# A change to a kernel

A Trainium2 kernel in raw Bass. Each change is traced through the code before it is run; then its result is given, and at the end why.

## The kernel

This version passes the check below. Parts that the changes do not touch are left out, as marked.

~~~python
from contextlib import ExitStack
from dataclasses import dataclass, field
import concourse.bass as bass
from concourse import mybir
F32 = mybir.dt.float32
BF16 = mybir.dt.bfloat16
I32 = mybir.dt.int32
ALU = mybir.AluOpType
ACT = mybir.ActivationFunctionType
AX_X = mybir.AxisListType.X
DVE = mybir.EngineType.DVE
ACTIVATION = mybir.EngineType.Activation
P = 128
CHUNKS = 4
GROUP = CHUNKS * P
WINDOW = 64
# ... lines 17 to 37 left out
SETS = 3
CODE_SETS = 5
EDGE_SLOTS = 4
SUPERS, CAP = 8, 28
# ... lines 42 to 48 stand in the diff
@dataclass
class Pass:
# ... lines 51 to 65 left out
def gnn_kernel(nc, x, src, dst, edge_attr, edge_weight, W1, b1, W2, b2,
               mlp_w1, mlp_b1, mlp_w2, mlp_b2, lin1_w, lin2_w, lin2_b, lin_w, lin_b, out):
    N, F = x.shape
# ... lines 69 to 72 left out
    NC = NG * CHUNKS
# ... lines 74 to 76 left out
    NB = -(-N // P)
# ... lines 78 to 86 left out
    PT = SUPERS * CAP
    PG = PT // CHUNKS
# ... lines 89 to 119 left out
        for i, part in enumerate(spread(TILE_CHUNKS, slots)):
            plan.onehots[start + i] = [(number * TILE_CHUNKS + q, BUILT[number], q) for q in part]
    def place_product(plan, order, start, slots):
        for i, part in enumerate(spread(NB, slots)):
# ... lines 124 to 152 left out
        before = None
# ... lines 154 to 206 left out
    def last_packed(j):
        done = [h for h in range(PG + 1) if h == PG
                or packed_edge(CHUNKS * h) * N / E - SLACK >= (j + 1) * P]
        return min(done)
    PACKED_UPDATES, PACKED_TAIL = {}, []
    at = -1
    for j in range(NB):
        at = max(at + 1, last_packed(j))
        if at < PG:
# ... lines 216 to 221 stand in the diff
        def psum(name, shape):
            return ctx.enter_context(nc.psum_tensor(name, shape, F32))
        def sem(name):
            return ctx.enter_context(nc.semaphore(name))
# ... lines 226 to 231 stand in the diff
        z_nodes = sb("z_nodes", [P, NB, F], stack=early_x)
        W1_sb = sb("W1_sb", [P, H], stack=early_x)
        W2_sb = sb("W2_sb", [P, HM, F], stack=early_x)
        W1_T = sb("W1_T", [P, HM, P], stack=early_x)
        b1_cols = sb("b1_cols", [P, HM, P], stack=early_x)
        early_x.close()
        late_x = ExitStack()
        attr_T = sb("attr_T", [R, 3, GROUP], stack=late_x)
        hidden_T = sb("hidden_T", [P, 2, CHUNKS, P], stack=late_x)
        mlp_w1_sb = sb("mlp_w1_sb", [R, P], stack=late_x)
        mlp_w2_sb = sb("mlp_w2_sb", [P, F], stack=late_x)
        mlp_b1_col = sb("mlp_b1_col", [P, 1], stack=late_x)
        mlp_b2_all = sb("mlp_b2_all", [3, F], stack=late_x)
        b2_split = sb("b2_split", [3, 2, F], BF16, stack=late_x)
        b2_pick = sb("b2_pick", [3, F], stack=late_x)
        b2_parts = sb("b2_parts", [3, F], BF16, stack=late_x)
        b2_ones = sb("b2_ones", [3, P], BF16, stack=late_x)
        lin2_sb = sb("lin2_sb", [P, F], stack=late_x)
# ... lines 250 to 257 stand in the diff
        packed_T = sb("packed_T", [RF, 2, WIDE])
        early = ExitStack()
# ... lines 260 to 305 left out
        inv_count = sb("inv_count", [P, NB])
# ... lines 307 to 315 left out
        z_T = sb("z_T", [P, SETS, P])
        z_row = sb("z_row", [P, SETS, P])
        h2_T = sb("h2_T", [P, SETS, P])
        row_out = sb("row_out", [P, SETS, F])
        x_in = sb("x_in", [P, SETS, F])
        stats2 = sb("stats2", [P, SETS, 6])
        mv2 = sb("mv2", [P, SETS, 2])
        std2 = sb("std2", [P, SETS])
        rstd2 = sb("rstd2", [P, SETS])
        ident = sb("ident", [P, P])
        triangle = sb("triangle", [P, P], BF16)
        ones_b = sb("ones_b", [P, 2], BF16)
        ones = sb("ones", [P, P])
# ... lines 329 to 331 left out
        W12 = sb("W12", [P, F])
        b12_all = sb("b12_all", [P, F])
# ... lines 334 to 339 stand in the diff
        part_i = src_idx[:].rearrange("p g k -> p (g k)")
        iota_lo_i = ring[:].rearrange("p s k f -> p (s k f)").bitcast(I32).rearrange(
# ... lines 342 to 346 left out
        iota_i = z_row[:].rearrange("p s f -> p (s f)")[:, 0:CHUNKS * WINDOW].bitcast(I32)
        step_up, step_over = h2_T[:, 0, :], h2_T[:, 1, :]
        active = table_in[:].rearrange("p s b f -> p (s b f)").bitcast(BF16)[:, 0:NC]
        junk = x_in[:].rearrange("p s f -> p (s f)").bitcast(BF16)
# ... lines 351 to 353 left out
        low_row = row_out[0:1].rearrange("p s f -> p (s f)")[:, 0:NG]
        low_row_i = low_row.bitcast(I32)
        ps_banks = psum("ps_banks", [P, 5, 512])
        ps_count, ps_window = ps_banks[:, 0:4, :], ps_banks[:, 4, 0:WINDOW]
        ps_agg = ps_banks[:, 3:5, :]
        ps_product = psum("ps_product", [P, 512])
        ps_node = psum("ps_node", [P, 512])
        ps_pack = psum("ps_pack", [P, 512])
# ... lines 362 to 404 left out
        table_ready = sem("table_ready")
# ... lines 406 to 411 stand in the diff
        W12_done = sem("W12_done")
        W12_ready = sem("W12_ready")
# ... lines 414 to 441 left out
        flushed = [None] + [sem(f"flushed_{c}") for c in (1, 2, 3)]
# ... lines 443 to 454 left out
        z_ready = [None] + [sem(f"z_ready_{c}") for c in (1, 2, 3)]
        row_ready = [None] + [sem(f"row_ready_{c}") for c in (1, 2, 3)]
        table_stored = sem("table_stored")
        row_stored = [sem(f"row_stored_{b}") for b in range(SETS)]
        x_block = [sem(f"x_block_{b}") for b in range(SETS)]
        mid_stored = [sem(f"mid_stored_{b}") for b in range(SETS)]
# ... lines 461 to 470 left out
        z_row_ready = sem("z_row_ready")
# ... lines 472 to 480 stand in the diff
        v_added = sem("v_added")
        def wait(eng, semaphore, count):
            if not (isinstance(count, int) and count <= 0):
                eng.wait_ge(semaphore, count)
        def hold(eng):
            eng.sem_inc(held, 1)
        def in_set(b):
            return len(range(b, NB, SETS))
        def wait_stored(eng, c):
            for b in range(SETS):
                eng.wait_ge(row_stored[b], 16 * in_set(b) * (c - 1))
        def wait_row_free(eng, c, j):
            b = j % SETS
            wait(eng, row_stored[b], 16 * (in_set(b) * (c - 1) + j // SETS))
# ... lines 495 to 502 left out
        def node_bank(i):
            return ps_count[:, i, :]
        def start_bank(q):
# ... lines 506 to 511 stand in the diff
            eng.wait_ge(flag_ready, 1)
# ... lines 513 to 523 left out
        def _(sp):
# ... lines 525 to 536 left out
                sp.dma_start(to[HALF - 1:HALF, 1, 0:TAIL], row(of[E - TAIL:E])).then_inc(loaded, 16)
            for i in range(PARTS):
# ... lines 539 to 544 stand in the diff
                               (mlp_b2_all[:], mlp_b2.partition_broadcast(3))):
                    sp.dma_start(to, of).then_inc(late_loaded, 16)
                for to, of in ((mlp_b1_col[:], mlp_b1), (lin2_b_col[:], lin2_b)):
                    sp.dma_start(to, column(of), allow_slow_non_contiguous=True).then_inc(late_loaded, 16)
            def store_row(c, j):
                sp.wait_ge(row_ready[c], j + 1)
                n = LAST_ROWS if c == 3 and j == NB - 1 else P
                to = (None, table[2], table[3], out)[c]
                sp.dma_start(to[j * P:j * P + n, :], row_out[0:n, j % SETS, :]
                             ).then_inc(row_stored[j % SETS], 16)
            def load_x(c, j):
                b = j % SETS
                if c == 2:
                    wait(sp, mid_stored[b], 16 * (j // SETS))
                    n = LAST_ROWS if j == NB - 1 else P
                    sp.dma_start(x_in[0:n, b, :], x[j * P:j * P + n, :]).then_inc(x_block[b], 16)
                else:
# ... lines 562 to 567 stand in the diff
            def load_attr(q):
                s = q % EDGE_SLOTS
# ... lines 570 to 603 left out
            def load_attr_T(h):
                s = h % 3
# ... lines 606 to 612 stand in the diff
                    if c == 2:
                        sp.wait_ge(block_used[1], NB * len(KEPT))
                        for b in range(2):
# ... lines 616 to 621 stand in the diff
                            load_table(b)
                    for n in range(SLOT_COUNT[c]):
# ... lines 624 to 635 left out
                        if c == 1 and n - 1 in plan.updates:
                            store_row(1, plan.updates[n - 1])
# ... lines 638 to 651 left out
                    if c == 1:
                        left = [plan.updates[SLOT_COUNT[1] - 1]] if SLOT_COUNT[1] - 1 in plan.updates else []
                        for j in left + plan.tail:
                            store_row(1, j)
                    else:
                        first = NB - len(plan.tail)
                        for j in range(first - 1, NB):
                            if j >= first and j + 1 < NB:
                                load_x(2, j + 1)
                            store_mid(j)
                            store_row(2, j)
                load_x(3, 0)
                for h in range(PG):
                    if h + 2 < PG:
                        load_attr_T(h + 2)
                    if h in PACKED_UPDATES:
                        j = PACKED_UPDATES[h]
                        if j + 1 < NB:
                            load_x(3, j + 1)
# ... lines 671 to 683 stand in the diff
                    store_row(1, j)
                for j in range(NB):
                    load_x(2, j)
                    store_mid(j)
                    store_row(2, j)
# ... lines 689 to 712 left out
            def link(ins):
                chain[0] += 1
                ins.then_inc(pool_chain, 1)
                pool.wait_ge(pool_chain, chain[0])
# ... lines 717 to 822 left out
        def _(act):
# ... lines 824 to 846 left out
            nc.scalar.copy(iota_lo[:], iota_lo_i).then_inc(hist_iota, 1)
            act.wait_ge(weight_T_ready, 2)
            halves(ps_count, angle).then_inc(weight_copied, 1)
# ... lines 850 to 858 left out
            for b in range(NB):
                last = nc.scalar.activation(scratch[:, b, :], nodes[:, b, :], ACT.Square,
                                            bias=minus_mean[:, b:b + 1], accum_out=var[:, b:b + 1])
            last.then_inc(act_chain, 1)
            act.wait_ge(act_chain, 2)
            nc.scalar.activation(std[:], var[:], ACT.Sqrt, bias=eps_col[:, 0:1], scale=1.0 / F
# ... lines 865 to 871 left out
            for q in range(-(-NB // 4)):
                act.wait_ge(table_turned, q + 1)
                n = min(4, NB - 4 * q) * P
                nc.scalar.copy(acc[:, 4 * q * P:4 * q * P + n], start_bank(q)[:, 0:n]
                               ).then_inc(start_ready, 1)
            act.wait_ge(angle_ready, 1)
            nc.scalar.activation(angle[:], angle[:], ACT.Sin, bias=half_pi[:, 0:1],
                                 scale=-6.283185307179586).then_inc(sin_ready, 1)
            act.wait_ge(params_loaded, PARAMS)
            act.wait_ge(W1_turned, 1)
# ... lines 882 to 888 stand in the diff
                    act.wait_ge(block_used[2], NB * (PLAN[2].tiles.index(BUILT[number - 1]) + 1))
# ... lines 890 to 892 left out
                nc.scalar.copy(adjacency[:, b, :, CLEAR:COLS],
                               zeros[:, 0:COLS - CLEAR].unsqueeze(1).to_broadcast([P, 2 * HIGH, COLS - CLEAR])
                               ).then_inc(cleared, 1)
            def chunk_columns(chunks):
                if not chunks:
                    return []
                tile, first = chunks[0][1:]
                at = tile * TILE_CHUNKS + first
                _, columns = nc.values_load_multi_w_load_instructions(
                    chunk_at[0:1, at:at + len(chunks)], engines=[ACTIVATION], min_val=0, max_val=COLS - SPAN,
                    skip_runtime_bounds_check_because="the fast path has been tested for it")
                return columns
# ... lines 905 to 920 left out
            def split_high(c, b):
# ... lines 922 to 924 left out
                nc.scalar.copy(parts[0], source).then_inc(high_ready, 1)
            def split_middle(c, b):
                source, parts = half_blocks(c, b)
                act.wait_ge(rest_ready, SPLITS * (c - 1) + b + 1)
                nc.scalar.copy(parts[1], source).then_inc(middle_ready, 1)
# ... lines 930 to 940 left out
            def pack_out(q):
# ... lines 942 to 948 left out
                for k in range(CHUNKS):
                    wait(act, packed_out, q * CHUNKS + k)
                    nc.scalar.copy(packed_T[:, run % 2, bass.ds(at[k], WINDOW)],
                                   ps_pack[0:RF, k * WINDOW:(k + 1) * WINDOW]).then_inc(packed_out, 1)
            def node_2(j, part, bank):
                b = j % SETS
                if part == 0:
                    act.wait_ge(var2_ready, j + 1)
                    nc.scalar.activation(std2[:, b:b + 1], mv2[:, b, 1:2], ACT.Sqrt, bias=eps_col[:, 0:1]
# ... lines 958 to 961 left out
                if part == 2:
# ... lines 963 to 976 stand in the diff
                nc.scalar.activation(hidden_T[:, slot, :, :], bank.rearrange("p (k e) -> p k e", k=CHUNKS),
                                     ACT.Silu, bias=mlp_b1_col[:, 0:1]).then_inc(hidden_ready, 1)
            def fast_path():
                act.wait_ge(early_done, 1)
# ... lines 981 to 1030 left out
                if last in PLAN[2].updates:
                    for part in range(3):
                        node_2(PLAN[2].updates[last], part, ps_node)
# ... lines 1034 to 1037 left out
                silu(0, 0, hidden_bank(0))
                for h in range(PG):
# ... lines 1040 to 1053 stand in the diff
                    for part in range(3):
                        node_2(j, part, ps_node)
                act.wait_ge(late_loaded, LATE)
                def body(i):
                    for s in range(SLOTS):
                        g = SLOTS * i + s
                        wait(act, edge_turned, g + 1)
                        nc.scalar.copy(attr_T[:, s % 2, :], ps_product[0:R, :]).then_inc(edge_T_ready, 1)
# ... lines 1062 to 1069 stand in the diff
            vec = nc.vector
            chain = [0]
            def link(ins):
                chain[0] += 1
                ins.then_inc(dve_chain, 1)
                dve.wait_ge(dve_chain, chain[0])
# ... lines 1076 to 1080 left out
            vec.memset(ones[:], 1.0)
# ... lines 1082 to 1117 left out
            vec.tensor_tensor_scan(sum_row[:, 1:NC + 1], ones[0:1, 0:1].to_broadcast([1, NC]), total_row, 0.0,
                                   ALU.mult, ALU.add).then_inc(sums_ready, 1)
# ... lines 1120 to 1138 left out
            vec.tensor_scalar(degree[:], inv_count[:], 1.0, None, ALU.add).then_inc(degree_ready, 1)
            dve.wait_ge(root_ready, 1)
            link(vec.reciprocal(dinv[:], dinv[:]))
            dve.wait_ge(std_ready, 1)
            link(vec.reciprocal(row_scale[:], std[:]))
            link(vec.tensor_tensor(row_scale[:], row_scale[:], dinv[:], ALU.mult))
            dve.wait_ge(z_nodes_ready, 1)
            for i in range(PARTS):
                zi = z_nodes[:, i * BP:(i + 1) * BP, :]
                vec.scalar_tensor_tensor(
                    out=zi, in0=zi, scalar=0.0,
                    in1=row_scale[:, i * BP:(i + 1) * BP].unsqueeze(2).to_broadcast([P, BP, F]),
                    op0=ALU.max, op1=ALU.mult).then_inc(table_ready, 1)
            dve.wait_ge(disorder_summed, 1)
            link(vec.tensor_reduce(wrong[:], ps_pack[0:1, NB:NB + 2], AX_X, ALU.add))
            link(vec.tensor_scalar(wrong[:], wrong[:], 0.0, None, ALU.is_equal))
            dve.wait_ge(slack_ready, 1)
            link(vec.tensor_reduce(excess[:], slack[:], AX_X, ALU.max))
            link(vec.scalar_tensor_tensor(out=fast[:], in0=excess[:], scalar=0.0, in1=wrong[:],
# ... lines 1158 to 1164 stand in the diff
            def tiled(v):
                return v.rearrange("p (t c) -> p t c", c=TILE_CHUNKS)
# ... lines 1167 to 1172 left out
            link(vec.tensor_scalar(code_f, code_T[:], float(SPAN), float(CODE_ONE), ALU.mult, ALU.add))
            dve.wait_ge(chunk_bases_spread, 1)
            link(vec.tensor_tensor(tiled(column), of_tiles(fields[:, 0, 0:NC]), tiled(ps_node[:, 0:NT]), ALU.subtract))
            inner = tiled(column)[:, :, 0:TILE_CHUNKS - 1]
            link(vec.tensor_tensor(shared, of_tiles(fields[:, 0, 0:NC])[:, :, 0:TILE_CHUNKS - 1],
                                   ps_product[:, 0:NT - TILES].rearrange("p (t c) -> p t c", t=TILES), ALU.is_equal))
            link(vec.scalar_tensor_tensor(out=shared, in0=inner, scalar=float(1 - SPAN), in1=shared,
                                          op0=ALU.add, op1=ALU.mult))
            link(vec.tensor_tensor(inner, inner, shared, ALU.subtract))
            link(vec.tensor_tensor(code_f, code_f, column, ALU.add))
            link(vec.tensor_copy(code_T[:], code_f))
            link(vec.tensor_scalar(code_T[:], code_T[:], 16, None, ALU.logical_shift_left))
            first = of_tiles(fields[0:1, 0, 0:NC])
            vec.tensor_tensor(tiled(chunk_at[:]), first, first[:, :, 0:1].to_broadcast([1, TILES, TILE_CHUNKS]),
                              ALU.subtract)
            vec.tensor_copy(tile_at[:].unsqueeze(2), first[:, :, 0:1]).then_inc(codes_ready, 1)
# ... lines 1189 to 1198 left out
            vec.scalar_tensor_tensor(out=angle[:], in0=angle[:], scalar=-1.0, in1=angle[:],
                                     op0=ALU.mult, op1=ALU.max).then_inc(angle_ready, 1)
# ... lines 1201 to 1208 left out
            dve.wait_ge(W12_ready, 1)
            dve.wait_ge(start_ready, -(-NB // 4))
            dve.sem_inc(early_done, 1)
# ... lines 1212 to 1264 left out
            def read_packed(run):
# ... lines 1266 to 1268 left out
                vec.tensor_copy(packed_base[:], ps_pack[:, 128:128 + CAP]).then_inc(packed_bases, 1)
# ... lines 1270 to 1275 left out
            def columns(j):
                return acc[:, j * P:(j + 1) * P]
            def node_1(j, part, bank):
                b = j % SETS
                if part == 0:
                    wait_acc()
                    vec.tensor_scalar(z_T[:, b, :], columns(j), 1.0, None, ALU.mult).then_inc(z_ready[1], 1)
                if part == 1:
                    dve.wait_ge(y_done, j + 1)
                    vec.scalar_tensor_tensor(out=z_row[:, b, :], in0=bank[:, 0:F], scalar=dinv[:, j:j + 1],
                                             in1=b12_all[:], op0=ALU.mult, op1=ALU.add).then_inc(z_scaled, 1)
                    wait_row_free(dve, 1, j)
                    dve.wait_ge(z_scaled, j + 1)
                    vec.tensor_scalar(row_out[:, b, :], z_row[:, b, :], dinv[:, j:j + 1], None, ALU.mult
                                      ).then_inc(row_ready[1], 1)
# ... lines 1291 to 1293 left out
            def node_2(j, part, bank):
                b = j % SETS
                zb, xb = z_row[:, b, :], x_in[:, b, :]
                if part == 0:
                    wait_acc()
                    vec.tensor_scalar(z_T[:, b, :], columns(j), 1.0, None, ALU.mult).then_inc(z_ready[2], 1)
                    dve.wait_ge(z_ready[2], j + 1)
                    acc_done(vec.tensor_scalar(columns(j), zeros[:], 1.0, None, ALU.mult), acc_reset[2], j + 1)
                if part == 1:
                    dve.wait_ge(turned, j + 1)
                    wait(dve, z_turned, j - SETS + 1)
                    vec.scalar_tensor_tensor(out=zb, in0=bank[:, 0:F], scalar=dinv[:, j:j + 1], in1=b2_all[:],
                                             op0=ALU.mult, op1=ALU.add).then_inc(z_summed, 1)
                    dve.wait_ge(z_summed, 2 * j + 1)
                    dve.wait_ge(x_block[b], 16 * (j // SETS + 1))
                    vec.tensor_tensor(xb, xb, zb, ALU.add).then_inc(z_summed, 1)
# ... lines 1310 to 1313 left out
                if part == 2:
                    dve.wait_ge(std2_ready, j + 1)
                    vec.reciprocal(rstd2[:, b:b + 1], std2[:, b:b + 1]).then_inc(rstd2_ready, 1)
# ... lines 1317 to 1338 stand in the diff
                dve.wait_ge(late_loaded, LATE)
                high, middle = b2_split[:, 0, :], b2_split[:, 1, :]
# ... lines 1341 to 1345 left out
                link(vec.tensor_scalar(b2_pick[:], high, ident[0:3, 0:1], None, ALU.mult))
                link(vec.scalar_tensor_tensor(out=b2_pick[:], in0=middle, scalar=ident[0:3, 1:2], in1=b2_pick[:],
                                              op0=ALU.mult, op1=ALU.add))
                vec.scalar_tensor_tensor(out=b2_parts[:], in0=mlp_b2_all[:], scalar=ident[0:3, 2:3], in1=b2_pick[:],
                                         op0=ALU.mult, op1=ALU.add).then_inc(bias_ready, 1)
            def fast_path():
# ... lines 1352 to 1409 left out
                def packed_message(h):
# ... lines 1411 to 1413 left out
                    for k in range(CHUNKS):
                        last = vec.scalar_tensor_tensor(
                            out=ring[:, s, k, :], in0=ps_filter[:, h % 2, k * P:(k + 1) * P],
                            scalar=packed_cut[:, CHUNKS * h + k:CHUNKS * h + k + 1], in1=ring[:, s, k, :],
                            op0=ALU.mult, op1=ALU.mult)
                    last.then_inc(message_ready, 1)
                def packed_flush(h):
                    _, at = nc.values_load_multi_w_load_instructions(
                        packed_base_i[0:1, CHUNKS * h:CHUNKS * (h + 1)], engines=[DVE], min_val=0, max_val=N - 1,
                        skip_runtime_bounds_check_because="a packed tile's first dst is a node")
                    dve.wait_ge(summed[3], h + 1)
                    for k in range(CHUNKS):
                        wait_acc()
                        to = acc[:, bass.ds(at[k], WINDOW)]
                        acc_done(vec.tensor_tensor(to, to, ps_agg[:, h % 2, k * WINDOW:(k + 1) * WINDOW], ALU.add),
                                 flushed[3], CHUNKS * h + k + 1)
                dve.wait_ge(late_loaded, LATE)
# ... lines 1431 to 1450 stand in the diff
                chain[0] = links_before
# ... lines 1452 to 1456 left out
                def message(i, s):
# ... lines 1458 to 1460 left out
                    for k in range(CHUNKS):
                        last = vec.scalar_tensor_tensor(
                            out=ring[:, s, k, :], in0=ps_filter[:, s % 2, k * P:(k + 1) * P],
                            scalar=fields[:, 2, bass.ds(g * CHUNKS + k, 1)],
                            in1=ring[:, s, k, :], op0=ALU.mult, op1=ALU.mult)
                    last.then_inc(message_ready, 1)
                def general_windows(c, g, s):
                    wait(dve, window_moved, g * (NW + 1) + (c - 1) * NG * (NW + 1))
                    vec.tensor_copy(iota_w[:], iota_f[:]).then_inc(window_moved, 1)
                    with dve.Fori(0, NW) as w:
# ... lines 1471 to 1478 left out
                        vec.tensor_tensor(to, to, ps_agg[:, s % 2, 0:WINDOW], ALU.add).then_inc(flushed[c], 1)
                        vec.tensor_scalar(iota_w[:], iota_w[:], float(WINDOW), None, ALU.add
                                          ).then_inc(window_moved, 1)
                for c in (1, 2, 3):
# ... lines 1483 to 1491 left out
                                stage_indices(c, g + SLOTS, s)
# ... lines 1493 to 1500 stand in the diff
                            else:
                                (node_1, node_2)[c - 1](j, part, ps_node)
# ... lines 1503 to 1506 left out
        def _(pe):
            mm, turn = nc.tensor.matmul, nc.tensor.transpose
            def rows_turned(tile, ps, semaphore):
                for t in range(2):
                    for k in range(CHUNKS):
                        last = turn(ps[:, t, k * HALF:(k + 1) * HALF], tile[:, t, k * P:(k + 1) * P],
                                    ident[0:HALF, 0:HALF])
# ... lines 1514 to 1526 left out
            first = fields[0:1, 0, 0:NC]
# ... lines 1528 to 1551 left out
            mm(ps_pack[0:1, NB:NB + 2], ones[:, 0:1], disorder[:], start=True, stop=True).then_inc(disorder_summed, 1)
# ... lines 1553 to 1560 left out
            for b in range(NB):
# ... lines 1562 to 1566 left out
                last = turn(start_bank(q)[:, b % 4 * P:(b % 4 + 1) * P], z_nodes[:, b, :], ident[:])
# ... lines 1568 to 1570 left out
            for lo, hi, ps in ((0, 512, ps_count[:, 0, :]), (512, NC, ps_count[:, 1, 0:NC - 512])):
                last = mm(ps, triangle[:], active[:, lo:hi], start=True, stop=True)
# ... lines 1573 to 1575 left out
            for m in range(HM):
                last = turn(ps_node[:, m * P:(m + 1) * P], W1_sb[:, m * P:(m + 1) * P], ident[:])
            last.then_inc(W1_turned, 1)
            pe.wait_ge(W1_T_ready, 1)
            pe.wait_ge(b1_ready, 1)
            for ps, left in ((ps_product[:, 0:F], W1_T), (ps_product[:, F:2 * F], b1_cols)):
# ... lines 1582 to 1587 stand in the diff
                pe.wait_ge(gathered[s], rows_gathered(c, n))
                wait(pe, flushed[c], n)
                for k in range(CHUNKS):
                    last = mm(ps_window, ring[:, s, k, :], onehot[:, n % 2, k, :],
                              start=(k == 0), stop=(k == CHUNKS - 1))
                last.then_inc(summed[c], 1)
            def count_chunk(m, tile, q):
# ... lines 1595 to 1598 left out
                for half in range(2):
                    last = mm(chunk_banks(m)[:, half, :], left(m),
                              code_onehot[:, m % CODE_SETS, half * HIGH * SPAN:(half + 1) * HIGH * SPAN],
                              start=True, stop=(q == 0))
                for half in range(2) if q else ():
                    shared = code_onehot[:, (m - 1) % CODE_SETS, half * HIGH * SPAN:(half + 1) * HIGH * SPAN]
                    last = mm(chunk_banks(m)[:, half, :].rearrange("p (b n) -> p b n", n=SPAN)[:, :, 0], left(m - 1),
# ... lines 1606 to 1640 left out
            def node_1(j, part, bank):
                b = j % SETS
                if part == 0:
                    pe.wait_ge(z_ready[1], j + 1)
                    if bank is ps_node:
                        wait(pe, acc_reset[1], j)
                    mm(bank[:, 0:F], z_T[:, b, :], W12[:], start=True, stop=True).then_inc(y_done, 1)
                if part == 1:
                    pe.wait_ge(row_ready[1], j + 1)
                    turn(bank[:, P:2 * P], row_out[:, b, :], ident[:]).then_inc(y_T_done, 1)
            def node_2(j, part, bank):
                b = j % SETS
                if part == 0:
                    pe.wait_ge(z_ready[2], j + 1)
                    if bank is ps_node:
                        wait(pe, row_ready[2], j)
                    turn(bank[:, 0:P], z_T[:, b, :], ident[:]).then_inc(turned, 1)
                if part == 1:
                    pe.wait_ge(z_row_ready, j + 1)
                    turn(bank[:, P:2 * P], z_row[:, b, :], ident[:]).then_inc(z_turned, 1)
# ... lines 1661 to 1678 stand in the diff
                   b2_parts[:].unsqueeze(1).to_broadcast([3, CHUNKS, F]), start=True, stop=False)
                wait(pe, hidden_ready, g + 1)
                for k in range(CHUNKS):
                    last = mm(ps_filter[:, slot, k * P:(k + 1) * P], hidden_T[:, slot, k, :],
                              mlp_w2_sb[:], start=False, stop=(k == CHUNKS - 1))
                last.then_inc(filter_ready, 1)
            def fast_path():
                pe.wait_ge(early_done, 1)
                for c in (1, 2):
                    plan = PLAN[c]
                    node = (node_1, node_2)[c - 1]
                    if c == 2:
                        pe.wait_ge(flushed[1], SLOT_COUNT[1])
# ... lines 1692 to 1736 left out
                def hidden(h):
                    pe.wait_ge(attr_T_loaded[h % 3], 16 * (h // 3 + 1))
                    wait(pe, hidden_ready, h - 1)
                    mm(hidden_bank(h), mlp_w1_sb[:], attr_T[:, h % 3, :], start=True, stop=True).then_inc(hidden_done, 1)
                def sum_packed(h):
                    pe.wait_ge(message_ready, h + 1)
                    pe.wait_ge(onehot_ready[3], h + 1)
                    wait(pe, flushed[3], CHUNKS * (h - 1))
                    for k in range(CHUNKS):
                        last = mm(ps_agg[:, h % 2, k * WINDOW:(k + 1) * WINDOW], ring[:, h % SLOTS, k, :],
                                  onehot[:, h % 2, k, :], start=True, stop=True)
                    last.then_inc(summed[3], 1)
                pe.wait_ge(bias_ready, 1)
                pe.wait_ge(tile_added[2], TILES)
                pe.wait_ge(flushed[2], SLOT_COUNT[2])
                pe.wait_ge(packed_read, SUPERS)
                def unused_products(bank, count):
                    for _ in range(count):
                        mm(ps_agg[:, bank, 0:COLS], table_parts[:, 0, 0, :], adjacency[:, 0, 0, :],
                           start=True, stop=True)
                hidden(0)
# ... lines 1758 to 1784 stand in the diff
                for c in (1, 2, 3):
                    if c == 3:
                        pe.wait_ge(bias_ready, 1)
                    def body(i):
                        for s in range(SLOTS):
                            g = SLOTS * i + s
                            if c == 3:
# ... lines 1792 to 1797 left out
                                for k in range(CHUNKS):
                                    last = turn(ps_product[0:R, k * P:(k + 1) * P], edge_in[:, s, k, 0:R], ident[:])
# ... lines 1800 to 1802 left out
                                mm(ps_pack[:], mlp_w1_sb[:], attr_T[:, s % 2, :], start=True, stop=True
# ... lines 1804 to 1809 left out
                            with pe.Fori(0, NW) as w:
                                wait(pe, onehot_ready[c], g * NW + w + 1)
                                for k in range(CHUNKS):
                                    last = mm(ps_agg[:, s % 2, 0:WINDOW], ring[:, s, k, :], onehot[:, s % 2, k, :],
                                              start=(k == 0), stop=(k == CHUNKS - 1))
# ... lines 1815 to 1822 stand in the diff
                            else:
                                (node_1, node_2)[c - 1](j, part, ps_node)
# ... lines 1825 to 1828 left out
def kernel(**inputs):
# ... lines 1830 to 1835 left out
    for name in _INS:
        a = _np.ascontiguousarray(inputs[name])
        arrays[f"in_{name}_dram"] = a
        args.append(nc.dram_tensor(f"in_{name}_dram", a.shape, _mybir.dt.from_np(a.dtype), kind="ExternalInput").ap())
# ... lines 1840 to 1844 left out
~~~

## The check

Each version is built for the chip and then run in the instruction-level simulator with its race detector on. The run must end, and the outputs must be finite and agree with the reference within bounds. A version can fail by a data race, a semaphore race, a deadlock, NaN or inf, wrong values, a read of memory that it has not written, or a refusal by the build. The simulator fills memory that was never written with NaN and refuses most reads of bytes that still belong to an earlier tile. The race detector takes semaphore waits and drains, with what follows from them, as order. Queue order serves between TensorE's matmuls and transposes, except in the row-tile case below; on another engine it does not order a compute instruction's write after an earlier compute instruction's read, whatever the distance. It also counts as data races, when nothing orders them, two engines on one PSUM bank and 32-partition quadrant, reads included; two matmuls from different row tiles of one tiling mode into one bank and quadrant; and two Pool instructions in which different Q7 cores both read or both write the same 16 partitions, the cores being counted from each operand's start partition. A wait on an engine's compute instruction covers its earlier compute instructions. Most reads of SBUF or PSUM bytes last written under another tensor's name are refused, padding included.

## Change 1, to the kernel above

~~~diff
--- before.py
+++ after.py
@@ -42,7 +42,6 @@
 PACK_SLACK = 128
 FIRST_PACK = 9
 WARM_UP = 24
-KEEP_WARM = 6
 CODE_ONE = 0x3F80
 ROUND = 1.5 * 2.0 ** 23
 FIELDS = 3
@@ -216,6 +215,7 @@
             PACKED_UPDATES[at] = j
         else:
             PACKED_TAIL.append(j)
+    assert len(PACKED_TAIL) <= 2
     with ExitStack() as ctx:
         def sb(name, shape, dt=F32, stack=ctx):
             return stack.enter_context(nc.sbuf_tensor(name, shape, dt))
@@ -226,6 +226,7 @@
         table = [None] + [nc.dram_tensor(f"node_table_{c}", [NB * P, F], F32, kind="Internal").ap()
                           for c in (1, 2, 3)]
         x_mid = nc.dram_tensor("x_mid", [NB * P, F], F32, kind="Internal").ap()
+        inv_rows = nc.dram_tensor("inv_rows", [NB, P], F32, kind="Internal").ap()
         kept_tiles = nc.dram_tensor("kept_tiles", [len(KEPT), P, NB * COLS], BF16, kind="Internal").ap()
         packed_attr = nc.dram_tensor("packed_attr", [R, PT * P], F32, kind="Internal").ap()
         early_x = ExitStack()
@@ -250,8 +251,7 @@
         lin2_b_col = sb("lin2_b_col", [P, 1], stack=late_x)
         lin_sb = sb("lin_sb", [P, F], stack=late_x)
         lin_b_all = sb("lin_b_all", [P, F], stack=late_x)
-        scale_diag = sb("scale_diag", [P, P], stack=late_x)
-        scale_all = sb("scale_all", [P, P], stack=late_x)
+        scale_in = sb("scale_in", [P, SETS, P], stack=late_x)
         iota_f = sb("iota_f", [P, CHUNKS, WINDOW], stack=late_x)
         iota_w = sb("iota_w", [P, CHUNKS, WINDOW], stack=late_x)
         late_x.close()
@@ -334,6 +334,7 @@
         b1_col = sb("b1_col", [P, HM])
         b2_all = sb("b2_all", [P, F])
         lin1_sb = sb("lin1_sb", [P, F])
+        inv_out = x_in[0:NB, SETS - 1, :]
         packed_rel, packed_cut = packed_dst[:, 0, :], packed_dst[:, 1, :]
         test_row = packed_dst[0:1].rearrange("p f t -> p (f t)")
         dst_T = pack_at
@@ -406,6 +407,9 @@
         table_turned = sem("table_turned")
         start_ready = sem("start_ready")
         early_done = sem("early_done")
+        inv_ready = sem("inv_ready")
+        inv_turned = sem("inv_turned")
+        inv_stored = sem("inv_stored")
         W1_turned = sem("W1_turned")
         W1_T_ready = sem("W1_T_ready")
         b1_ready = sem("b1_ready")
@@ -472,9 +476,6 @@
         z_turned = sem("z_turned")
         h2_ready = sem("h2_ready")
         xf_done = sem("xf_done")
-        diag_ready = sem("diag_ready")
-        scale_done = sem("scale_done")
-        scale_ready = sem("scale_ready")
         u_done = sem("u_done")
         u_ready = sem("u_ready")
         v_done = sem("v_done")
@@ -506,6 +507,10 @@
             return (ps_agg[:, 0, :], ps_agg[:, 1, :], ps_count[:, 0, :], ps_count[:, 1, :])[q % 4]
         def chunk_banks(m):
             return ps_count[:, m % 2 * 2:m % 2 * 2 + 2, 0:HIGH * SPAN]
+        def u_bank(j):
+            return (ps_pack if j in PACKED_TAIL[1:] else ps_node)[:, 0:P]
+        def v_bank(j):
+            return ps_count[:, 0 if j in PACKED_TAIL[1:] else 2, 0:F]
         def hidden_bank(h):
             return (ps_product[:], ps_pack[:])[h % 2]
         def branch(eng, fast_path, general_path):
@@ -539,6 +544,9 @@
                 sp.wait_ge(table_ready, i + 1)
                 sp.dma_start(table[1][i * BP * P:(i + 1) * BP * P, :].rearrange("(b p) f -> p b f", p=P),
                              z_nodes[:, i * BP:(i + 1) * BP, :]).then_inc(table_stored, 16)
+            def store_inverse():
+                sp.wait_ge(early_done, 1)
+                sp.dma_start(inv_rows, inv_out).then_inc(inv_stored, 16)
             def late_params():
                 for to, of in ((mlp_w1_sb[:], mlp_w1), (mlp_w2_sb[:], mlp_w2), (lin2_sb[:], lin2_w),
                                (lin_sb[:], lin_w), (lin_b_all[:], lin_b.partition_broadcast(P)),
@@ -562,6 +570,7 @@
                     sp.wait_ge(mid_stored[b], 16 * in_set(b))
                     wait(sp, row_ready[3], j - SETS + 1)
                     sp.dma_start(x_in[:, b, :], x_mid[j * P:(j + 1) * P, :]).then_inc(x_block[b], 16)
+                    sp.dma_start(scale_in[:, b, :], inv_rows[j, :].partition_broadcast(P)).then_inc(x_block[b], 16)
             def store_mid(j):
                 sp.wait_ge(z_summed, 2 * (j + 1))
                 sp.dma_start(x_mid[j * P:(j + 1) * P, :], x_in[:, j % SETS, :]).then_inc(mid_stored[j % SETS], 16)
@@ -606,7 +615,7 @@
                 wait(sp, hidden_done, h - 2)
                 sp.dma_start(attr_T[:, s, :], packed_attr[:, h * GROUP:(h + 1) * GROUP]).then_inc(attr_T_loaded[s], 16)
             def fast_path():
-                sp.wait_ge(early_done, 1)
+                store_inverse()
                 for c in (1, 2):
                     plan = PLAN[c]
                     before = -1
@@ -616,6 +625,7 @@
                             sp.wait_ge(tile_kept[b], 16 * PARTS * len([t for t in range(len(KEPT)) if t % 2 == b]))
                         for i in range(PARTS):
                             load_tile(LOADED[0], i)
+                        sp.wait_ge(inv_stored, 16)
                         load_x(2, 0)
                         wait_stored(sp, 2)
                         for b in range(2):
@@ -671,13 +681,13 @@
                         if j:
                             store_row(3, j - 1)
                 first = NB - len(PACKED_TAIL)
-                store_row(3, first - 1)
-                for j in PACKED_TAIL:
-                    if j + 1 < NB:
-                        load_x(3, j + 1)
+                for j in PACKED_TAIL[1:]:
+                    load_x(3, j)
+                for j in range(first - 1, NB):
                     store_row(3, j)
             def general_path():
-                sp.wait_ge(early_done, 1)
+                store_inverse()
+                sp.wait_ge(inv_stored, 16)
                 sp.wait_ge(table_stored, 16 * PARTS)
                 late_params()
                 for j in range(NB):
@@ -882,7 +892,9 @@
             nc.scalar.copy(W1_T[:], ps_node[:, 0:H].rearrange("p (m i) -> p m i", m=HM)).then_inc(W1_T_ready, 1)
             act.wait_ge(W12_done, 1)
             nc.scalar.copy(W12[:], ps_product[:, 0:F])
-            nc.scalar.copy(b12_all[:], ps_product[:, F:2 * F]).then_inc(W12_ready, 1)
+            nc.scalar.copy(b12_all[:], ps_product[:, F:2 * F])
+            act.wait_ge(inv_turned, 1)
+            nc.scalar.copy(inv_out, ps_pack[0:NB, 0:P]).then_inc(W12_ready, 1)
             def clear(number):
                 b = buffer_of(1 if number <= len(KEPT) else 2, BUILT[number])
                 if number > len(KEPT):
@@ -963,14 +975,10 @@
                     act.wait_ge(xf_done, j + 1)
                     wait_row_free(act, 2, j)
                     nc.scalar.copy(row_out[:, b, :], bank[:, 2 * P:2 * P + F]).then_inc(row_ready[2], 1)
-            def node_3(j, part):
-                if part == 0:
-                    act.wait_ge(scale_done, j + 1)
-                    nc.scalar.copy(scale_all[:], ps_count[:, 2, P:2 * P]).then_inc(scale_ready, 1)
-                if part == 1:
-                    act.wait_ge(u_done, j + 1)
-                    nc.scalar.activation(z_row[:, j % SETS, :], ps_node[:, 0:P], ACT.Silu, bias=lin2_b_col[:, 0:1]
-                                         ).then_inc(u_ready, 1)
+            def node_3(j):
+                act.wait_ge(u_done, j + 1)
+                nc.scalar.activation(z_row[:, j % SETS, :], u_bank(j), ACT.Silu, bias=lin2_b_col[:, 0:1]
+                                     ).then_inc(u_ready, 1)
             def silu(g, slot, bank):
                 wait(act, filter_ready, g - 1)
                 wait(act, hidden_done, g + 1)
@@ -1040,14 +1048,11 @@
                     if h + 1 < PG:
                         silu(h + 1, (h + 1) % 2, hidden_bank(h + 1))
                     if h - 1 in PACKED_UPDATES:
-                        node_3(PACKED_UPDATES[h - 1], 1)
-                    if h in PACKED_UPDATES:
-                        node_3(PACKED_UPDATES[h], 0)
+                        node_3(PACKED_UPDATES[h - 1])
                 if PG - 1 in PACKED_UPDATES:
-                    node_3(PACKED_UPDATES[PG - 1], 1)
+                    node_3(PACKED_UPDATES[PG - 1])
                 for j in PACKED_TAIL:
-                    node_3(j, 0)
-                    node_3(j, 1)
+                    node_3(j)
             def general_path():
                 act.wait_ge(early_done, 1)
                 for j in range(NB):
@@ -1062,8 +1067,7 @@
                         silu(g, s % 2, ps_pack[:])
                 sweep(act, body)
                 for j in range(NB):
-                    node_3(j, 0)
-                    node_3(j, 1)
+                    node_3(j)
             branch(act, fast_path, general_path)
         @block.vector
         def _(dve):
@@ -1158,7 +1162,7 @@
                                           op0=ALU.is_le, op1=ALU.mult))
             vec.tensor_copy(fast_i[:], fast[:]).then_inc(flag_ready, 1)
             link(vec.tensor_scalar(inv_count[:], inv_count[:], 1.0, None, ALU.max))
-            link(vec.reciprocal(inv_count[:], inv_count[:]))
+            vec.reciprocal(inv_count[:], inv_count[:]).then_inc(inv_ready, 1)
             dve.wait_ge(src_copied, 1)
             def of_tiles(v):
                 return v[:, 0:SC * TILES].rearrange("p (t c) -> p t c", c=SC)[:, :, 0:TILE_CHUNKS]
@@ -1317,22 +1321,17 @@
                     dve.wait_ge(rstd2_ready, j + 1)
                     vec.tensor_scalar(zb, xb, mv2[:, b, 0:1], rstd2[:, b:b + 1], ALU.subtract, ALU.mult
                                       ).then_inc(z_row_ready, 1)
-            def diagonal(j):
-                wait(dve, scale_done, j)
-                vec.tensor_scalar(scale_diag[:], ident[:], inv_count[:, j:j + 1], None, ALU.mult).then_inc(diag_ready, 1)
             def node_3(j, part):
                 b = j % SETS
                 if part == 0:
-                    dve.wait_ge(scale_ready, j + 1)
+                    dve.wait_ge(x_block[b], 16 * in_set(b) + 32 * (j // SETS + 1))
                     wait_acc()
-                    vec.tensor_tensor(z_T[:, b, :], columns(j), scale_all[:], ALU.mult).then_inc(z_ready[3], 1)
+                    vec.tensor_tensor(z_T[:, b, :], columns(j), scale_in[:, b, :], ALU.mult).then_inc(z_ready[3], 1)
                 if part == 1:
                     dve.wait_ge(v_done, j + 1)
                     wait_row_free(dve, 3, j)
-                    vec.tensor_tensor(row_out[:, b, :], ps_count[:, 2, 0:F], lin_b_all[:], ALU.add
-                                      ).then_inc(v_added, 1)
+                    vec.tensor_tensor(row_out[:, b, :], v_bank(j), lin_b_all[:], ALU.add).then_inc(v_added, 1)
                     dve.wait_ge(v_added, j + 1)
-                    dve.wait_ge(x_block[b], 16 * (in_set(b) + j // SETS + 1))
                     vec.tensor_tensor(row_out[:, b, :], row_out[:, b, :], x_in[:, b, :], ALU.add
                                       ).then_inc(row_ready[3], 1)
             def split_bias():
@@ -1431,20 +1430,18 @@
                 for h in range(PG):
                     packed_onehot(h)
                     packed_message(h)
-                    if h - 1 in PACKED_UPDATES:
-                        node_3(PACKED_UPDATES[h - 1], 1)
-                    if h in PACKED_UPDATES:
-                        diagonal(PACKED_UPDATES[h])
                     if h:
                         packed_flush(h - 1)
                     if h in PACKED_UPDATES:
                         node_3(PACKED_UPDATES[h], 0)
+                    if h - 1 in PACKED_UPDATES:
+                        node_3(PACKED_UPDATES[h - 1], 1)
+                packed_flush(PG - 1)
+                for j in PACKED_TAIL:
+                    node_3(j, 0)
                 if PG - 1 in PACKED_UPDATES:
                     node_3(PACKED_UPDATES[PG - 1], 1)
-                packed_flush(PG - 1)
                 for j in PACKED_TAIL:
-                    diagonal(j)
-                    node_3(j, 0)
                     node_3(j, 1)
             links_before = chain[0]
             def general_path():
@@ -1493,8 +1490,6 @@
                     sweep(dve, body)
                     last_acc[0] = (flushed[c], NG * NW)
                     for j in range(NB):
-                        if c == 3:
-                            diagonal(j)
                         for part in range(2 if c == 3 else 3):
                             if c == 3:
                                 node_3(j, part)
@@ -1582,6 +1577,8 @@
                 for m in range(HM):
                     last = mm(ps, left[:, m, :], W2_sb[:, m, :], start=(m == 0), stop=(m == HM - 1))
             last.then_inc(W12_done, 1)
+            pe.wait_ge(inv_ready, 1)
+            turn(ps_pack[0:NB, 0:P], inv_count[:], ident[:]).then_inc(inv_turned, 1)
             def sum_window(c, n):
                 s = n % SLOTS
                 pe.wait_ge(onehot_ready[c], n + 1)
@@ -1661,18 +1658,16 @@
                 if part == 2:
                     pe.wait_ge(h2_ready, j + 1)
                     mm(bank[:, 2 * P:2 * P + F], h2_T[:, b, :], lin1_sb[:], start=True, stop=True).then_inc(xf_done, 1)
-            def scales(j):
-                pe.wait_ge(diag_ready, j + 1)
-                wait(pe, row_ready[3], j)
-                mm(ps_count[:, 2, P:2 * P], ones[:], scale_diag[:], start=True, stop=True).then_inc(scale_done, 1)
             def node_3(j, part):
                 b = j % SETS
                 if part == 0:
                     pe.wait_ge(z_ready[3], j + 1)
-                    mm(ps_node[:, 0:P], lin2_sb[:], z_T[:, b, :], start=True, stop=True).then_inc(u_done, 1)
+                    wait(pe, u_ready, j)
+                    mm(u_bank(j), lin2_sb[:], z_T[:, b, :], start=True, stop=True).then_inc(u_done, 1)
                 if part == 1:
                     pe.wait_ge(u_ready, j + 1)
-                    mm(ps_count[:, 2, 0:F], z_row[:, b, :], lin_sb[:], start=True, stop=True).then_inc(v_done, 1)
+                    wait(pe, row_ready[3], j - 1 if j in PACKED_TAIL[1:] else j)
+                    mm(v_bank(j), z_row[:, b, :], lin_sb[:], start=True, stop=True).then_inc(v_done, 1)
             def edge_filter(g, slot):
                 wait(pe, message_ready, g - 1)
                 mm(ps_filter[:, slot, :].rearrange("p (k f) -> p k f", k=CHUNKS), b2_ones[:],
@@ -1758,27 +1753,24 @@
                 for h in range(PG):
                     if h + 1 < PG:
                         hidden(h + 1)
-                    if h - 1 in PACKED_UPDATES:
-                        node_3(PACKED_UPDATES[h - 1], 0)
                     if h == 0:
                         unused_products(1, WARM_UP)
                         pe.wait_ge(row_ready[2], NB)
                     edge_filter(h, h % 2)
                     if h - 1 in PACKED_UPDATES:
+                        node_3(PACKED_UPDATES[h - 1], 0)
+                    if h:
+                        sum_packed(h - 1)
+                    if h - 1 in PACKED_UPDATES:
                         node_3(PACKED_UPDATES[h - 1], 1)
-                    if h:
-                        wait(pe, flushed[3], CHUNKS * (h - 2))
-                        unused_products((h - 1) % 2, KEEP_WARM)
-                        sum_packed(h - 1)
-                    if h in PACKED_UPDATES:
-                        scales(PACKED_UPDATES[h])
                 if PG - 1 in PACKED_UPDATES:
                     node_3(PACKED_UPDATES[PG - 1], 0)
+                sum_packed(PG - 1)
+                if PG - 1 in PACKED_UPDATES:
                     node_3(PACKED_UPDATES[PG - 1], 1)
-                sum_packed(PG - 1)
                 for j in PACKED_TAIL:
-                    scales(j)
                     node_3(j, 0)
+                for j in PACKED_TAIL:
                     node_3(j, 1)
             def general_path():
                 pe.wait_ge(early_done, 1)
@@ -1815,8 +1807,6 @@
                                 last.then_inc(summed[c], 1)
                     sweep(pe, body)
                     for j in range(NB):
-                        if c == 3:
-                            scales(j)
                         for part in range((2, 3, 2)[c - 1]):
                             if c == 3:
                                 node_3(j, part)
~~~

### Trace

1. The diff in order.
- Constants: `KEEP_WARM` is removed and `assert len(PACKED_TAIL) <= 2` added.
- Memory: DRAM `inv_rows [NB, P]` is added. `scale_diag` and `scale_all` become `scale_in [P, SETS, P]`. `inv_out` is a view of `x_in` slot 2, rows 0:NB.
- Semaphores: three `inv_*` added, `diag_ready`, `scale_done` and `scale_ready` removed.
- Banks: `u_bank` is `ps_node`, or `ps_pack` for the second tail block. `v_bank` is bank 2, or bank 0 for that block.
- SP: `store_inverse`, a second DMA on `x_block[b]`, and a reordered tail.
- ACT: copies `ps_pack[0:NB, 0:P]` to `inv_out`; `node_3` has one part.
- DVE: the reciprocal posts `inv_ready`; `diagonal` goes; part 0 waits on `x_block`; loop and tail are reordered.
- PE: a transpose of `inv_count`; `scales` and the keep-warm products go; loop and tail are reordered.

2. Prelude chain. DVE's max is a `link`, so the reciprocal reads finished bytes and posts `inv_ready`. PE executes `turn(ps_pack[0:NB, 0:P], inv_count[:], ident[:])`: input [P, NB], output [NB, P], an fp32 transpose into one bank. ACT waits on `inv_turned` and copies PSUM to SBUF, legal by the Trainium skill's PSUM page. Its completion now raises `W12_ready`, which also covers the `W12` and `b12_all` copies before it. DVE waits on `W12_ready` before `sem_inc(early_done)`, and SP reads `inv_out` after `early_done`. Producer to store is closed. Is there a cycle? `inv_ready` follows `disorder_summed`, whose matmul stands before the W1 turns on PE, and nothing printed before it needs `W12_ready`. No cycle.

3. Does the transpose collide in `ps_pack`? DVE's read `ps_pack[0:1, NB:NB + 2]` precedes `inv_ready`. Earlier ACT reads are covered by `W1_T_ready`. `read_packed` and later PE writes come after `early_done`. DVE lines 1189-1198 and 1201-1208 are not printed. The printed DVE reads after the reciprocal are of `ps_node` and `ps_product`.

4. The dropped `link` on the reciprocal: the chain number rises only inside `link`, so later counts still agree. The only DVE reader afterwards was `diagonal`, now gone. PE reads under `inv_ready`.

5. `inv_out` lies in `x_in`, also viewed as `junk`. Could `junk` be written late? Its users are not printed; any DVE use before `inv_ready` is ordered through `inv_turned`. The next printed writer of slot 2 is `load_x(2, 2)`. SP waits for `inv_stored` 16 before `load_x(2, 0)` in the fast path, and at the head of the general path. The same wait precedes every read of `inv_rows`.

6. Values: `inv_rows[j, p]` is `inv_count[p, j]`, node 128j+p. `partition_broadcast(P)` puts that row on all feature partitions, and `columns(j)` is features by nodes. This equals the former ones-times-diagonal product.

7. Two DMAs share `x_block[b]`; the DMA page warns of in-flight DMAs on one semaphore. After pass 2 the count is 16·in_set(b). For j=0 the wait is that plus 32, for j=3 plus 64. Only both full transfers reach it unless the next pair can start. `load_x(3, 3)` waits `row_ready[3] >= 1`, raised by part 1 of block 0, after part 0 of block 0 passed its wait. So no later increment fills the count. Pass-2 waits are past too, since pass-3 loads wait `mid_stored[b]` at its full count. The same `row_ready` closes the write of `scale_in` slot 0 after its read, and part 1's `x_in` read follows part 0's wait on DVE.

8. Space: `scale_in` is 1536 bytes against 1024, so `late_x` grows 512. Its bytes are reused by `packed_T [RF, 2, WIDE]`, among others. WIDE and SP lines 638-651 are left out, so that overlay cannot be added up. `lin_sb` and `lin_b_all` lie just beside it. SP reaches `load_x(3, 0)` after `store_row(2, NB-1)`, which follows `row_ready[2]` at NB.

9. Loop, PG = 224/4 = 56, update j at h-1 and its next step at h. DVE h-1: flush(h-2), part 0 of j. PE h: `edge_filter(h)`, part 0 of j, `sum_packed(h-1)`, part 1 of j. ACT h: `silu(h+1)`, then `node_3(j)`. DVE h: message(h), flush(h-1), part 0 of j+1 if present, then part 1 of j. PE's `sum_packed(h-1)` needs message h-1 and flushes up to 4(h-2), from DVE h-2 and earlier. ACT's silu needs `hidden(h+1)`, issued first on PE h. No circular wait, also with consecutive updates: part 1 of j on PE waits `row_ready[3] >= j`, DVE's work of step h-1. The first trip has no update at h-1; `row_ready[2]` NB is still waited. The removed keep-warm wait `flushed[3]` remains inside `sum_packed`.

10. Slot reuse. `z_T` slot of j+3 is written after DVE part 1 of at least j+1, whose `v_done` covers PE's read of block j. `z_row` is overwritten by ACT after `u_done`, which follows the older v matmul in PE order. `ps_node` is rewritten after `wait(pe, u_ready, j)`.

11. Tail with two blocks, f and f+1. SP loaded f at update f-1, and loads f+1 when row f-2 is done. DVE finished row f-2 by h=55 at the latest, before the tail, so part 0 of f+1 is not stuck. DVE then does flush(55), part 0 of f and f+1, part 1 of f-1 if at 55, then part 1 of f and f+1. PE: v of f-1, u of f, u of f+1 (after `u_ready` f+1), v of f (after row f-1), v of f+1 (after row f). Each wait is raised earlier in the others' order.

12. Are the tail banks free? `ps_pack` last held `hidden(55)`; `edge_filter(55)` waited `hidden_ready` 56, so ACT finished reading. If `ps_filter` occupies bank 0 (definition not printed), its DVE reads end by `message_ready` 56, waited in `sum_packed(55)`. Bank 0 is then written after that wait. In the general path `z_ready[3]` follows all of DVE's messages.

13. Does the assert hold? SLACK, N and E are not printed. The last block may fall into the tail, and the code is written for a tail of two; nothing printed contradicts it. SP then stores f-1 through NB-1, each once, and `row_stored` counts match. Semaphores: three in, three out.

14. Weighing: no fault is established. The riskiest new access is `scale_in` on a shared `x_block[b]`, closed by `dve.wait_ge(x_block[b], 16 * in_set(b) + 32 * (j // SETS + 1))` with SP's `wait(sp, row_ready[3], j - SETS + 1)`. What stays open is unprinted: `junk` users, the overlay of `late_x`, and the assert. The forecast is a pass.

Verdict before the run: it passes the check (chance of passing: 80 in 100).

### Result

The version passed the check. It also gave the right result on a Trainium2 chip.

## Why change 1 passed

A near version failed with a data race:

~~~text
PsumBankConflict: PSUM bank conflict (core 0): PE WRITE(ps_banks) and the earlier DVE READ(ps_banks) both use PSUM bank 2, partitions 0-31, and nothing orders them: the earlier instruction is DVE instruction #2753 and engine PE is only synchronized with DVE instructions through #2752.
Prior Instruction I-29380 : DVE TensorTensor wait:S[row_stored_1]>=752 out=[dt.float32@row_out_set+128:[[384, 128], [1, 128]]] in=[dt.float32@ps_banks_set+1024:[[2560, 128], [1, 128]], dt.float32@lin_b_all_set:[[128, 128], [1, 128]]] op=AluOpType.add  update:S[v_added]++1
[cut]
~~~

From that version to this one:

~~~diff
--- before.py
+++ after.py
@@ -1667,5 +1667,5 @@
                 if part == 1:
                     pe.wait_ge(u_ready, j + 1)
-                    wait(pe, row_ready[3], j - SETS + 1 if j in PACKED_TAIL else j)
+                    wait(pe, row_ready[3], j - 1 if j in PACKED_TAIL[1:] else j)
                     mm(v_bank(j), z_row[:, b, :], lin_sb[:], start=True, stop=True).then_inc(v_done, 1)
             def edge_filter(g, slot):
~~~

The tightest place is the reuse of PSUM bank 2 around the packed tail. `v_bank(j)` is bank 2 for every block except those in `PACKED_TAIL[1:]`, which take bank 0. With f the first tail block, v of f-1 and v of f share bank 2. DVE reads it in `vec.tensor_tensor(row_out[:, b, :], v_bank(j), lin_b_all[:], ALU.add)`.

The line that holds is `wait(pe, row_ready[3], j - 1 if j in PACKED_TAIL[1:] else j)`. For f it waits for f, so row f-1 is finished and its bank read with it. Block f+1 waits for only f, since it writes bank 0.

The near version waited `j - SETS + 1` for every tail block, so f waited for f-2, which covers rows through f-3. The named DVE read is at `ps_banks_set+1024`, that is 2 × 512, bank 2. Its wait 752 is 16 × 47. With slot 1 and a tail of at most two, that fits block 46 (2 × 16 + 15). The PE write is likely v of block 47, which waited for 45.

The rule is in the Trainium skill's PSUM page, and the message applies it: two engines must not access one bank and quadrant at once.

The trace in hindsight. The forecast was right. Step 11 has the deciding order, "v of f (after row f-1)", but uses it only against deadlock; no step tests the bank 2 read by DVE against that write, and step 14 names `scale_in` instead.

Step 11 is false in "v of f+1 (after row f)": `j - 1` gives `row_ready[3]` at least f, which is row f-1.

Step 10 is false, if `PG - 1` is in `PACKED_UPDATES` and the tail has two blocks, in "after DVE part 1 of at least j+1": for j = f-2 the tail guarantees only part 1 of j, which suffices.

Steps 3, 5, 8, 12 and 13 rested partly on left-out lines; the pass settles the doubts about `junk`, the `late_x` overlay and the assert for this run.

To carry over. When a change alternates PSUM banks for a tail and relaxes a wait there, list for each block the previous user of its own bank and check that the wait count covers that user's read, above all for the first tail block that still shares the old bank.
